# A change to a kernel

A Trainium2 kernel in raw Bass. Each change is traced through the code before it is run; then its result is given, and at the end why.

## The inputs

The reference program's inputs, by name, type and shape:

~~~text
x: float32 [64, 32, 256]
ctx_1024: float32 [64, 257, 256]
L0_xattn_Wk: float32 [256, 256]
L0_xattn_Wv: float32 [256, 256]
L0_xattn_bv: float32 [256]
L0_xattn_Wq: float32 [256, 256]
L0_xattn_bq: float32 [256]
L0_xattn_Wo: float32 [256, 256]
L0_xattn_bo: float32 [256]
L0_attn_w_qkv: float32 [256, 3072]
L0_attn_w_gate: float32 [256, 1024]
L0_attn_w_out: float32 [1024, 256]
L0_ffn_gate_w: float32 [8, 256]
L0_ffn_w1: float32 [8, 1024, 256]
L0_ffn_w2: float32 [8, 256, 1024]
L0_ffn_w3: float32 [8, 1024, 256]
~~~

## The kernel

This version passes the check below. Parts that the changes do not touch are left out, as marked.

~~~python
from contextlib import ExitStack
import numpy as np
import concourse.bass as bass
from concourse import mybir
F32 = mybir.dt.float32
F32R = mybir.dt.float32r
I32 = mybir.dt.int32
U32 = mybir.dt.uint32
ALU = mybir.AluOpType
ACT = mybir.ActivationFunctionType
AX = mybir.AxisListType
P = 128
B, T, D = 64, 32, 256
S = 257
DC = D // P
BT = P // T
NT = B // BT
KC = S // P
H, HD = 16, 64
HF = H * HD
FC = HF // P
E, HID = 8, 1024
HC = HID // P
TOP = 2
SLOT_TILES = (TOP * NT * P + E * (P - 1)) // P
SLOTS = SLOT_TILES * P
# ... lines 27 to 36 stand in the diff
C_STEP = C_IOTA + E
C_TILE = C_STEP + MAXT
# ... lines 39 to 50 stand in the diff
    c[:, C_IOTA:C_IOTA + E] = np.arange(E)
    c[:, C_STEP:C_STEP + MAXT] = P * np.arange(MAXT)
    c[:, C_TILE:C_TILE + SLOT_TILES] = np.arange(SLOT_TILES)
# ... lines 54 to 59 stand in the diff
        return
    eng.wait_ge(sem, value)
def skewed(eng, step, first, lo, hi, last):
    for t in range(first, lo):
        step(t, t % 2)
    with eng.Fori(0, (hi - lo) // 2) as i:
        for u in range(2):
            step(lo + 2 * i + u, (lo + u) % 2)
    for t in range(hi, last):
        step(t, t % 2)
def valid(t, n):
    return not isinstance(t, int) or 0 <= t < n
# ... lines 72 to 74 left out
def build(nc, ctx, a, out):
    BASE = 16512
    TOP_ADDR = 229344
# ... lines 78 to 82 left out
    at = {"low": BASE, "late": LATE_AT}
    def place(name, shape, dtype=F32, where="low"):
        n = 4
        for d in shape[1:]:
            n *= d
        t = nc.alloc_sbuf_tensor_at(name, shape, dtype, offset=at[where])
        at[where] += (n + 31) // 32 * 32
        return t
    con = place("con", [P, C_END])
# ... lines 92 to 94 left out
    half = place("half", [P, NT])
# ... lines 96 to 101 left out
    x_all = place("x_all", [P, NT, D])
    gw = place("gw", [P, DC, E])
    w_out = place("w_out", [P, FC, D])
    shared = at["low"]
    w13 = nc.alloc_sbuf_tensor_at("w13", [P, E, 2, DC, HID], F32, offset=W13_AT)
    ident = con[:, C_ID:C_ID + P]
    ones = con[:, C_ONES:C_ONES + P]
    wa_hi = nc.alloc_sbuf_tensor_at("wa_hi", [P, DC, 4 * HF], F32R, offset=TOP_ADDR - 2 * DC * 4 * HF * 4)
    wa_lo = nc.alloc_sbuf_tensor_at("wa_lo", [P, DC, 4 * HF], F32R, offset=TOP_ADDR - DC * 4 * HF * 4)
    SW = 512
    NPIECE = DC * 4 * HF // SW
    assert NPIECE == NT
    wq = place("wq", [P, DC, D], where="late")
    wk = place("wk", [P, DC, D], where="late")
    wv = place("wv", [P, DC, D], where="late")
    wo = place("wo", [P, DC, D], where="late")
    stage = place("stage", [P, 2, SW], where="late")
    ctx_n = place("ctx_n", [P, 2, BT, KC, D], where="late")
    ctx_t = place("ctx_t", [P, 2, BT, DC, S])
    ctx_l = place("ctx_l", [BT, 2, D])
# ... lines 122 to 128 left out
    bias = place("bias", [P, D])
    xn = place("xn", [P, 2, D])
    xnT = place("xnT", [P, 2, DC, P])
    qkT = place("qkT", [P, 2, DC, P])
    mx = place("mx", [P, 2, 1])
    nmx = place("nmx", [P, 2, 1])
    rs = place("rs", [P, 2, 1])
    rrs = place("rrs", [P, 2, 1])
    prob = place("prob", [P, 2, S + 3])
    p_last = place("p_last", [P, 2, BT])
    pT = place("pT", [P, 2, KC, P])
    pTl = place("pTl", [BT, 2, P])
    cn = place("cn", [P, D])
    cT = place("cT", [P, DC, P])
# ... lines 143 to 164 stand in the diff
    at["late"] = LATE_AT
    xn3 = place("xn3", [P, NT, D], where="late")
    assert at["late"] <= LATE_AT + EXP_BYTES
    xT3 = place("xT3", [P, 2, DC, P])
    IN_SLOTS = 4
    sc = place("sc", [P, NT, E])
    m8 = place("m8", [P, NT, 8])
    i8 = place("i8", [P, NT, 8], U32)
    i8f = place("i8f", [P, NT, 8])
    first = place("first", [P, NT, E])
    second = place("second", [P, NT, E])
    both = place("both", [P, NT, E])
# ... lines 177 to 204 left out
    hh = place("hh", [P, HC, P], F32R)
# ... lines 206 to 209 left out
    ps = ctx.enter_context(nc.psum_tensor("ps", [P, 8, 512], F32))
    xn_d = nc.dram_tensor("xn_d", ((NT + 1) * P, D), F32, kind="Internal").ap()
    def sem(name):
        return ctx.enter_context(nc.semaphore(name))
    l_con, l_wx, l_wo, l_z = (sem(n) for n in ("l_con", "l_wx", "l_wo", "l_z"))
    XQ = 4
    l_x = [sem(f"l_x{q}") for q in range(XQ)]
    l_stage = [sem("l_stage0"), sem("l_stage1")]
    l_ctxT = [sem("l_ctxT0"), sem("l_ctxT1")]
    l_ctxN = [sem("l_ctxN0"), sem("l_ctxN1")]
    l_w13 = sem("l_w13")
    s_st, s_var, s_part, s_sqrt, s_rstd, s_bvb, s_mm, s_ev, s_zero, s_split_hi, s_split_lo = (
        sem(n) for n in ("s_st", "s_var", "s_part", "s_sqrt", "s_rstd", "s_bvb", "s_mm", "s_ev", "s_zero", "s_split_hi", "s_split_lo"))
    (x_ln, x_tr, x_xnT, x_qk, x_qkT, x_sc, x_max, x_nmax, x_exp, x_plast, x_pt, x_pT, x_pv, x_norm, x_ct, x_cT,
# ... lines 224 to 233 stand in the diff
    g_keep = sem("g_keep")
    o_init = sem("o_init")
    (f_xs, f_xtr, f_xh, f_xl, f_up, f_dn, f_uhi, f_ulo, f_dhi, f_dlo, f_silu, f_h, f_t, f_hh, f_hl, f_y,
     f_st) = (sem("f_" + n) for n in (
         "xs", "xtr", "xh", "xl", "up", "dn", "uhi", "ulo", "dhi", "dlo", "silu", "h", "t", "hh", "hl",
         "y", "st"))
    f_w2 = [sem("f_w2a"), sem("f_w2b")]
    block = ctx.enter_context(nc.Block())
    X_LO, X_HI = 4, 12
    @block.sync
    def _(sp):
        for buf, name in ((wq, "Wq"), (wk, "Wk"), (wv, "Wv"), (wo, "WoT")):
            sp.dma_start(buf[:, :, :], a[name].rearrange("(c p) n -> p c n", p=P)).then_inc(l_wx, 16)
        for buf, name in ((bqc, "bq"), (bvc, "bv"), (bor, "bo")):
            sp.dma_start(buf[:, :], a[name]).then_inc(l_wx, 16)
        sp.dma_start(con[:, :], a["con"]).then_inc(l_con, 16)
        for q in range(XQ):
            n = NT // XQ
            sp.dma_start(x_all[:, q * n:(q + 1) * n, :], a["x"][:, q * n:(q + 1) * n, :]).then_inc(l_x[q], 16)
        def load(t, p):
            if not valid(t, NT):
                return
            wait(sp, x_sc, t - 1)
            sp.dma_start(ctx_t[:, p, :, :, :].rearrange("p b c s -> p (b c s)"), a["ctxT"][t, :, :]).then_inc(l_ctxT[p], 16)
            wait(sp, x_pv, t - 1)
            sp.dma_start(ctx_n[:, p, :, :, :].rearrange("p b c d -> p (b c d)"), a["ctxN"][t, :, :]).then_inc(l_ctxN[p], 16)
            sp.dma_start(ctx_l[:, p, :], a["ctxL"][t, :, :]).then_inc(l_ctxN[p], 16)
            wait(sp, s_split_lo, t - 1)
            sp.dma_start(stage[:, p, :], a["w_a"][:, bass.ds(t * SW, SW)]).then_inc(l_stage[p], 16)
        for t in range(2):
            load(t, t)
        sp.dma_start(w_out[:, :, :], a["w_out"].rearrange("(c p) n -> p c n", p=P)).then_inc(l_wo, 16)
        sp.dma_start(gw[:, :, :], a["gate"].rearrange("(c p) n -> p c n", p=P)).then_inc(l_wo, 16)
        for t in range(2, X_LO):
            load(t, t % 2)
        with sp.Fori(0, (X_HI - X_LO) // 2) as i:
            for u in range(2):
                load(X_LO + 2 * i + u, u)
        for t in range(X_HI, NT):
            load(t, t % 2)
        def load_expert(e):
# ... lines 275 to 284 stand in the diff
        sp.dma_start(out[0:NT * P, :].rearrange("(t p) d -> p t d", p=P), x_all[:, :, :]).then_inc(o_init, 16)
        for q in range(XQ):
            sp.wait_ge(g_ln, (q + 1) * NT // XQ)
            ts = slice(q * NT // XQ, (q + 1) * NT // XQ)
            sp.dma_start(xn_d[ts.start * P:ts.stop * P, :].rearrange("(t p) d -> p t d", p=P), xn3[:, ts, :]).then_inc(g_keep, 16)
        sp.wait_ge(g_keep, 16 * XQ)
        sp.wait_ge(g_tr, NT)
        load_expert(EARLY)
        def load_w2(t):
            e = sp.value_load(tile_e[0:1, bass.ds(t, 1)], min_val=0, max_val=E - 1)
            for c in range(2):
                wait(sp, f_dlo, 2 * (t - 1) + c + 1)
                sp.dma_start(w2_sb[:, c * HC // 2:(c + 1) * HC // 2, :].rearrange("p c d -> p (c d)"),
                             a["w2"][bass.ds(e, 1), :, c * HC // 2 * D:(c + 1) * HC // 2 * D].rearrange("e p n -> (e p) n")).then_inc(f_w2[c], 16)
        sp.wait_ge(r_done, 1)
        load_w2(0)
        with sp.Fori(1, SLOT_TILES) as t:
            load_w2(t)
        sp.wait_ge(f_st, 16 * SLOT_TILES)
    @block.gpsimd
    def _(pool):
# ... lines 306 to 310 left out
        hi_all = wa_hi[:, :, :].rearrange("p c n -> p (c n)")
        lo_all = wa_lo[:, :, :].rearrange("p c n -> p (c n)")
        with pool.Fori(0, NT // 2) as i:
            for p in range(2):
                t = 2 * i + p
                pool.wait_ge(x_ln, t + 1)
                row = x_all[:, bass.ds(t, 1), :].rearrange("p a d -> p (a d)")
                pool.tensor_tensor(row, row, bias[:, :], ALU.add).then_inc(x_bias, 1)
                pool.wait_ge(l_stage[p], 16 * i + 16)
                pool.tensor_copy(hi_all[:, bass.ds(t * SW, SW)], stage[:, p, :]).then_inc(s_split_hi, 1)
                pool.wait_ge(s_split_hi, t + 1)
                pool.tensor_tensor(lo_all[:, bass.ds(t * SW, SW)], stage[:, p, :],
                                   hi_all[:, bass.ds(t * SW, SW)].bitcast(F32), ALU.subtract).then_inc(s_split_lo, 1)
        def gather(t):
# ... lines 325 to 327 left out
            pool.indirect_dma_start(xs_sb[:, :], None, xn_d, bass.IndirectOffsetOnAxis(slot_row[:, t:t + 1], 0)).then_inc(f_xs, 16)
# ... lines 329 to 332 left out
        def scatter(t):
# ... lines 334 to 337 left out
            pool.indirect_dma_start(out, bass.IndirectOffsetOnAxis(slot_row[:, t:t + 1], 0), y_sb[:, :], None,
                                    compute_op=ALU.add).then_inc(f_st, 16)
# ... lines 340 to 345 left out
    def _(pe):
        def mm3(dst, l_hi, l_lo, r_hi, r_lo, first, last):
            pe.matmul(dst, l_hi, r_hi, start=first, stop=False)
            pe.matmul(dst, l_hi, r_lo, start=False, stop=False)
            return pe.matmul(dst, l_lo, r_hi, start=False, stop=last)
        pe.wait_ge(l_wx, 16 * 7)
        pe.wait_ge(l_con, 16)
        for dc in range(DC):
# ... lines 354 to 357 left out
        for dc in range(DC):
# ... lines 359 to 362 left out
        for dc in range(DC):
# ... lines 364 to 372 left out
        def tr(t, p):
# ... lines 374 to 380 left out
        def qk(t, p):
# ... lines 382 to 385 left out
            for oc in range(DC):
                for dc in range(DC):
                    m = pe.matmul(ps[:, 3, oc * P:(oc + 1) * P], m_qk[:, dc, oc * P:(oc + 1) * P], xnT[:, p, dc, :],
                                  start=dc == 0, stop=dc == DC - 1)
            m.then_inc(x_qk, 1)
        def scores(t, p):
# ... lines 392 to 396 left out
            for dc in range(DC):
                for b in range(BT):
                    m = pe.matmul(ps[b * T:(b + 1) * T, p, 0:S], qkT[:, p, dc, b * T:(b + 1) * T], ctx_t[:, p, b, dc, :],
                                  start=dc == 0, stop=dc == DC - 1, tile_position=(0, b * T))
            m.then_inc(x_sc, 1)
        def p_tr(t, p):
# ... lines 403 to 406 left out
            for kc in range(KC):
                pe.transpose(ps[:, 4, kc * P:(kc + 1) * P], prob[:, p, kc * P:(kc + 1) * P], ident)
            pe.transpose(ps[0:BT, 4, KC * P:(KC + 1) * P], p_last[:, p, :], ident).then_inc(x_pt, 1)
        def pv(t, p):
# ... lines 411 to 416 left out
            for kc in range(KC):
                for b in range(BT):
                    m = pe.matmul(ps[b * T:(b + 1) * T, 5, 0:D], pT[:, p, kc, b * T:(b + 1) * T], ctx_n[:, p, b, kc, :],
                                  start=False, stop=kc == KC - 1, tile_position=(0, b * T), skip_group_check=True)
            m.then_inc(x_pv, 1)
        def c_tr(t, p):
# ... lines 423 to 426 left out
            for dc in range(DC):
                m = pe.transpose(ps[:, 6, dc * P:(dc + 1) * P], cn[:, dc * P:(dc + 1) * P], ident)
            m.then_inc(x_ct, 1)
        def proj(t, p):
# ... lines 431 to 433 left out
            wait(pe, x_x1, t)
            for dc in range(DC):
                m = pe.matmul(ps[:, 7, 0:D], cT[:, dc, :], w_vo[:, dc, :], start=dc == 0, stop=dc == DC - 1)
            m.then_inc(x_out, 1)
        def xstep(t, p):
            scores(t, p)
            tr(t + 2, p)
            pv(t - 1, 1 - p)
            qk(t + 1, 1 - p)
            p_tr(t, p)
# ... lines 444 to 532 stand in the diff
                wait(pe, g_xT, t - 1)
                for dc in range(DC):
                    m = pe.transpose(ps[:, p, dc * P:(dc + 1) * P],
                                     xn3[:, t, dc * P:(dc + 1) * P], ident)
                m.then_inc(g_tr, 1)
            if valid(t - 1, NT):
                wait(pe, g_xT, t)
                wait(pe, g_sc, t - 2)
                for dc in range(DC):
                    m = pe.matmul(ps[:, 2 + 1 - p, 0:E], xT3[:, 1 - p, dc, :], gw[:, dc, :], start=dc == 0, stop=dc == DC - 1)
# ... lines 543 to 546 left out
        pe.matmul(ps[:, 4, 0:NT * E], con[:, C_LOW:C_LOW + P], both[:, :, :].rearrange("p t e -> p (t e)"), start=True, stop=True)
# ... lines 548 to 555 left out
        def xtr(t):
# ... lines 557 to 560 left out
            for dc in range(DC):
                m = pe.transpose(ps[:, 6, dc * P:(dc + 1) * P], xs_sb[:, dc * P:(dc + 1) * P], ident)
            m.then_inc(f_xtr, 1)
        def up(t):
# ... lines 565 to 567 left out
            for c in range(4):
                wait(pe, f_silu if c % 2 == 0 else f_h, 2 * t - 1 + c // 2)
                wait(pe, f_ulo, 4 * t + c + 1)
                for dc in range(DC):
                    cols = slice(dc * 512, (dc + 1) * 512)
                    m = mm3(ps[:, c, :], xh[:, dc, :], xl[:, dc, :], w_hi[:, c, cols], w_lo[:, c, cols],
                            dc == 0, dc == DC - 1)
                m.then_inc(f_up, 1)
        def down(t):
# ... lines 577 to 580 left out
            for c in range(HC):
                half_ = c // (HC // 2)
                if c % (HC // 2) == 0:
                    wait(pe, f_dlo, 2 * t + half_ + 1)
                cols = slice(c % (HC // 2) * D, (c % (HC // 2) + 1) * D)
                m = mm3(ps[:, 7, 0:D], hh[:, c, :], hl[:, c, :], w_hi[:, 4 + half_, cols], w_lo[:, 4 + half_, cols],
# ... lines 587 to 589 left out
        def htr(t):
# ... lines 591 to 594 left out
            for c in range(HC):
                m = pe.transpose(ps[:, 4 + c // 4, (c % 4) * P:(c % 4 + 1) * P], h_sb[:, c * P:(c + 1) * P], ident)
# ... lines 597 to 605 left out
        with pe.Fori(2, SLOT_TILES - 1) as t:
# ... lines 607 to 610 left out
    def _(act):
        act.wait_ge(s_mm, 1)
        act.activation(m_qk[:, :, :], ps[:, 0, :].rearrange("p (c d) -> p c d", c=DC), ACT.Copy).then_inc(s_ev, 1)
        act.wait_ge(s_mm, 2)
        act.activation(c_qk[:, :], ps[:, 1, 0:DC], ACT.Copy).then_inc(s_ev, 1)
        act.wait_ge(s_mm, 3)
        act.activation(w_vo[:, :, :], ps[:, 2, :].rearrange("p (c d) -> p c d", c=DC), ACT.Copy).then_inc(s_ev, 1)
        act.wait_ge(s_mm, 4)
        act.activation(bias[:, :], ps[:, 3, 0:D], ACT.Copy).then_inc(s_ev, 3)
        def deviation(n):
            act.wait_ge(s_var, n + 1)
            act.activation(rstd[n][:, :], rstd[n][:, :], ACT.Sqrt, bias=eps[:, 0:1]).then_inc(s_sqrt, 1)
        deviation(0)
        def xT_ev(t, p):
# ... lines 625 to 628 left out
            act.activation(xnT[:, p, :, :], ps[:, 2, 0:D].rearrange("p (c d) -> p c d", c=DC), ACT.Copy).then_inc(x_xnT, 1)
        def qk_ev(t, p):
# ... lines 631 to 634 left out
            for dc in range(DC):
                m = act.activation(qkT[:, p, dc, :], ps[:, 3, dc * P:(dc + 1) * P], ACT.Identity, bias=c_qk[:, dc:dc + 1])
            m.then_inc(x_qkT, 1)
        def exp(t, p):
# ... lines 639 to 642 left out
            act.activation(prob[:, p, 0:S], ps[:, p, 0:S], ACT.Exp, bias=nmx[:, p, :], scale=D ** -0.5,
                           accum_out=rs[:, p, :]).then_inc(x_exp, 1)
        def pT_ev(t, p):
# ... lines 646 to 649 left out
            act.activation(pT[:, p, :, :], ps[:, 4, 0:KC * P].rearrange("p (c d) -> p c d", c=KC), ACT.Copy)
            act.activation(pTl[:, p, :], ps[0:BT, 4, KC * P:(KC + 1) * P], ACT.Copy).then_inc(x_pT, 1)
        def cT_ev(t, p):
            if not valid(t, NT):
                return
            wait(act, x_ct, t + 1)
            wait(act, x_out, t)
            act.activation(cT[:, :, :], ps[:, 6, 0:D].rearrange("p (c d) -> p c d", c=DC), ACT.Copy).then_inc(x_cT, 1)
        def xstep(t, p):
            xT_ev(t + 2, p)
            exp(t, p)
            qk_ev(t + 1, 1 - p)
            pT_ev(t, p)
# ... lines 663 to 698 stand in the diff
            wait(act, g_mm, t - 1)
            act.activation(xT3[:, p, :, :], ps[:, p, 0:D].rearrange("p (c d) -> p c d", c=DC), ACT.Copy).then_inc(g_xT, 1)
        skewed(act, gstep, 0, 4, NT, NT)
        act.wait_ge(r_d, 1)
        act.activation(e1[:, :], dv[:, :], ACT.Exp).then_inc(r_e1, 1)
        def up_hi(t, cs, e):
            if not valid(t, SLOT_TILES):
                return
            for c in cs:
                wait(act, f_up, 4 * (t - 1) + c + 1)
                act.activation(w_hi[:, c, :].rearrange("p (c n) -> p c n", c=DC),
                               w13[:, bass.ds(e, 1), c % 2, :, c // 2 * 512:(c // 2 + 1) * 512].rearrange("p a c n -> p (a c) n"),
                               ACT.Copy).then_inc(f_uhi, 1)
        def down_hi(t):
            if not valid(t, SLOT_TILES):
                return
            for c in range(2):
# ... lines 716 to 718 left out
                act.activation(w_hi[:, 4 + c, :], src, ACT.Copy).then_inc(f_dhi, 1)
# ... lines 720 to 725 left out
        def x_hi(t):
# ... lines 727 to 730 left out
            act.activation(xh[:, :, :], ps[:, 6, 0:D].rearrange("p (c d) -> p c d", c=DC), ACT.Copy).then_inc(f_xh, 1)
        def y_ev(t):
# ... lines 733 to 736 left out
            act.activation(y_sb[:, :], ps[:, 7, 0:D], ACT.Identity, scale=slot_w[:, bass.ds(t, 1)]).then_inc(f_y, 1)
        def h_hi(t):
# ... lines 739 to 741 left out
            act.activation(hh[:, :, :], ps[:, 4:6, :].rearrange("p a (c d) -> p (a c) d", c=4), ACT.Copy).then_inc(f_hh, 1)
        def expert(t):
            return act.value_load(tile_e[0:1, bass.ds(t, 1)], min_val=0, max_val=E - 1) if valid(t, SLOT_TILES) else None
# ... lines 745 to 767 left out
    def _(dve):
        def row(t):
            return x_all[:, bass.ds(t, 1), :].rearrange("p a d -> p (a d)")
        def stats_of(t, n, done):
            dve.bn_stats(bn6[n][:, bass.ds(t, 1), :].rearrange("p a d -> p (a d)"), row(t)).then_inc(done, 1)
        def variance(n, done):
            even, odd = (lambda k: bn6[n][:, :, k]), (lambda k: bn6[n][:, :, 3 + k])
            dve.wait_ge(done, NT)
            dve.tensor_tensor(mean[n][:, :], even(1), odd(1), ALU.add).then_inc(s_part, 1)
            dve.tensor_tensor(half[:, :], even(1), odd(1), ALU.subtract).then_inc(s_part, 1)
            dve.tensor_tensor(rstd[n][:, :], even(2), odd(2), ALU.add).then_inc(s_part, 1)
            dve.wait_ge(s_part, 7 * n + 3)
            dve.tensor_scalar(mean[n][:, :], mean[n][:, :], 0.5, None, ALU.mult).then_inc(s_part, 1)
            dve.tensor_scalar(half[:, :], half[:, :], 0.5, None, ALU.mult).then_inc(s_part, 1)
            dve.wait_ge(s_part, 7 * n + 5)
            dve.tensor_tensor(sq[:, :], half[:, :], half[:, :], ALU.mult).then_inc(s_part, 1)
            dve.tensor_scalar(rstd[n][:, :], rstd[n][:, :], 1.0 / D, None, ALU.mult).then_inc(s_part, 1)
            dve.wait_ge(s_part, 7 * n + 7)
            dve.tensor_tensor(rstd[n][:, :], rstd[n][:, :], sq[:, :], ALU.add).then_inc(s_var, 1)
            dve.wait_ge(s_sqrt, n + 1)
            dve.reciprocal(rstd[n][:, :], rstd[n][:, :]).then_inc(s_rstd, 1)
            dve.wait_ge(s_rstd, n + 1)
        def normed(dst, t, n, done):
            dve.tensor_scalar(dst, row(t), mean[n][:, bass.ds(t, 1)], rstd[n][:, bass.ds(t, 1)],
                              ALU.subtract, ALU.mult).then_inc(done, 1)
        dve.memset(eps[:, :], LN_EPS)
        for q in range(XQ):
            dve.wait_ge(l_x[q], 16)
            for t in range(q * NT // XQ, (q + 1) * NT // XQ):
                stats_of(t, 0, s_st)
        dve.wait_ge(l_wx, 16 * 7)
        dve.wait_ge(l_con, 16)
        for ec in range(DC):
            dve.tensor_scalar(bvb[:, ec, :], ones, bvc[:, ec:ec + 1], None, ALU.mult).then_inc(s_bvb, 1)
        variance(0, s_st)
        def ln(t, p):
# ... lines 804 to 807 left out
        def maxes(t, p):
# ... lines 809 to 813 left out
            dve.tensor_scalar(nmx[:, p, :], mx[:, p, :], -(D ** -0.5), None, ALU.mult).then_inc(x_nmax, 1)
        def last_row(t, p):
# ... lines 816 to 818 left out
            dve.reciprocal(rrs[:, p, :], rs[:, p, :])
            dve.tensor_scalar(p_last[:, p, :], con[:, C_BATCH:C_BATCH + BT], prob[:, p, S - 1:S], None,
                              ALU.mult).then_inc(x_plast, 1)
        def norm(t, p):
# ... lines 823 to 827 left out
            dve.tensor_scalar(cn[:, :], ps[:, 5, 0:D], rrs[:, p, :], None, ALU.mult).then_inc(x_norm, 1)
        def x1(t, p):
# ... lines 830 to 833 left out
            dve.tensor_tensor(row(t), ps[:, 7, 0:D], row(t), ALU.add).then_inc(x_x1, 1)
        def xstep(t, p):
            maxes(t, p)
            last_row(t, p)
            norm(t - 1, 1 - p)
            x1(t - 2, p)
            if valid(t - 2, NT):
                wait(dve, x_x1, t - 1)
            ln(t + 3, 1 - p)
            if valid(t - 2, NT):
# ... lines 844 to 928 stand in the diff
            for c in cs:
                wait(dve, f_uhi, 4 * t + c + 1)
                dve.tensor_tensor(w_lo[:, c, :].rearrange("p (c n) -> p c n", c=DC),
                                  w13[:, bass.ds(e, 1), c % 2, :, c // 2 * 512:(c // 2 + 1) * 512].rearrange("p a c n -> p (a c) n"),
# ... lines 933 to 941 stand in the diff
                return
            normed(xn3[:, bass.ds(t, 1), :].rearrange("p a d -> p (a d)"), t, 2, g_ln)
        def pick(t, p):
            if not valid(t, NT):
                return
            wait(dve, g_mm, t + 1)
            dve.tensor_copy(sc[:, bass.ds(t, 1), :].rearrange("p a n -> p (a n)"), ps[:, 2 + p, 0:E]).then_inc(g_sc, 1)
        def gstep(t, p):
            g_lns(t + 2, p)
            pick(t, p)
        skewed(dve, gstep, -2, 4, NT - 2, NT)
        dve.wait_ge(g_sc, NT)
        for t in range(NT):
            dve.max(m8[:, t, :], sc[:, t, :]).then_inc(g_max, 1)
        dve.wait_ge(g_max, NT)
        for t in range(NT):
            dve.max_index(i8[:, t, :], m8[:, t, :], sc[:, t, :]).then_inc(g_idx, 1)
# ... lines 959 to 966 left out
        iota = con[:, C_IOTA:C_IOTA + E].rearrange("p (a e) -> p a e", a=1).to_broadcast([P, NT, E])
        for k, dst in enumerate((first, second)):
            link(dve.tensor_tensor(dst[:, :, :], i8f[:, :, k:k + 1].to_broadcast([P, NT, E]), iota, ALU.is_equal))
        dve.tensor_tensor(both[:, :, :], first[:, :, :], second[:, :, :], ALU.add).then_inc(r_sum, 1)
# ... lines 971 to 975 left out
        link(dve.tensor_scalar(dv[:, :], e1[:, :], 1.0, None, ALU.add))
        link(dve.reciprocal(top_w[:, 0, :], dv[:, :]))
        link(dve.tensor_tensor(top_w[:, 1, :], e1[:, :], top_w[:, 0, :], ALU.mult))
# ... lines 979 to 981 left out
        for d in (1, 2, 4, 8):
            link(dve.tensor_tensor(scan[1 - cur][:, 8:, :], scan[cur][:, 8:, :], scan[cur][:, 8 - d:8 - d + NT, :], ALU.add))
# ... lines 984 to 986 left out
        link(dve.tensor_tensor(cmp[:, :, :], total.rearrange("p (e a) -> p e a", a=1).to_broadcast([P, E, MAXT]),
                               con[:, C_STEP:C_STEP + MAXT].rearrange("p (a m) -> p a m", a=1).to_broadcast([P, E, MAXT]),
# ... lines 989 to 991 left out
        for d in (1, 2, 4):
            link(dve.tensor_tensor(tiles[1 - cur][:, 4:], tiles[cur][:, 4:], tiles[cur][:, 4 - d:4 - d + E], ALU.add))
            cur = 1 - cur
        end = tiles[cur]
        link(dve.tensor_tensor(cmp2[:, :, :], con[:, C_TILE:C_TILE + SLOT_TILES].rearrange("p (t a) -> p t a", a=1).to_broadcast([P, SLOT_TILES, E]),
                               end[:, 4:].rearrange("p (a e) -> p a e", a=1).to_broadcast([P, SLOT_TILES, E]), ALU.is_ge))
# ... lines 998 to 1000 left out
        link(dve.tensor_tensor(slot[:, :, :], ps[:, 4, 0:NT * E].rearrange("p (t e) -> p t e", e=E), seen[:, 7:7 + NT, :], ALU.add))
        link(dve.scalar_tensor_tensor(slot[:, :, :], end[:, 3:3 + E].rearrange("p (a e) -> p a e", a=1).to_broadcast([P, NT, E]),
                                      float(P), slot[:, :, :], ALU.mult, ALU.add))
        for k, chosen in enumerate((first, second)):
            link(dve.tensor_tensor(prod[:, :, :], chosen[:, :, :], slot[:, :, :], ALU.mult))
# ... lines 1006 to 1017 left out
        for k in range(TOP):
            half_ = slice(k * NT, (k + 1) * NT)
# ... lines 1020 to 1033 left out
        dve.scalar_tensor_tensor(slot_row[:, :], ps[:, 6, 0:SLOT_TILES], -1.0, spare[:, :], ALU.add, ALU.add).then_inc(r_done, 1)
# ... lines 1035 to 1041 left out
        def times(t, j):
# ... lines 1043 to 1046 left out
            cols = slice(j * 512, (j + 1) * 512)
            dve.tensor_tensor(h_sb[:, cols], h_sb[:, cols], ps[:, 2 * j + 1, :], ALU.mult).then_inc(f_h, 1)
# ... lines 1049 to 1110 left out
~~~

## The check

Each version is built for the chip and then run in the instruction-level simulator with its race detector on. The run must end, and the outputs must be finite and agree with the reference within bounds. A version can fail by a data race, a semaphore race, a deadlock, NaN or inf, wrong values, a read of memory that it has not written, or a refusal by the build. The simulator fills memory that was never written with NaN and refuses most reads of bytes that still belong to an earlier tile. The race detector takes semaphore waits and drains, with what follows from them, as order. Queue order serves between TensorE's matmuls and transposes, except in the row-tile case below; on another engine it does not order a compute instruction's write after an earlier compute instruction's read, whatever the distance. It also counts as data races, when nothing orders them, two engines on one PSUM bank and 32-partition quadrant, reads included; two matmuls from different row tiles of one tiling mode into one bank and quadrant; and two Pool instructions in which different Q7 cores both read or both write the same 16 partitions, the cores being counted from each operand's start partition. A wait on an engine's compute instruction covers its earlier compute instructions. Most reads of SBUF or PSUM bytes last written under another tensor's name are refused, padding included.

## Change 1, to the kernel above

~~~diff
--- before.py
+++ after.py
@@ -27,10 +27,10 @@
 MAXT = NT
 LN_EPS = 1e-5
 DEN_EPS = 1e-6
-V1 = HD + 1
 C_ID = 0
 C_MASK = C_ID + P
-C_LOW = C_MASK + P
+C_TWOS = C_MASK + T
+C_LOW = C_TWOS + P
 C_ONES = C_LOW + P
 C_BATCH = C_ONES + P
 C_IOTA = C_BATCH + BT
@@ -39,12 +39,14 @@
 C_I128 = C_TILE + SLOT_TILES
 C_ID1 = C_I128 + P
 C_SPARE1 = C_ID1 + NT
-C_END = C_SPARE1 + 1
+C_EPS2 = C_SPARE1 + 1
+C_END = C_EPS2 + 1
 def constants():
     c = np.zeros((P, C_END), np.float32)
     p = np.arange(P)
     c[:, C_ID:C_ID + P] = p[:, None] == p[None, :]
-    c[:, C_MASK:C_MASK + P] = (p[:, None] // T == p[None, :] // T) & (p[:, None] <= p[None, :])
+    c[:, C_MASK:C_MASK + T] = p[:, None] % T <= np.arange(T)[None, :]
+    c[:, C_TWOS:C_TWOS + P] = 2.0 * (p[:, None] // T == p[None, :] // T)
     c[:, C_LOW:C_LOW + P] = p[:, None] < p[None, :]
     c[:, C_ONES:C_ONES + P] = 1.0
     c[:, C_BATCH:C_BATCH + BT] = p[:, None] // T == np.arange(BT)[None, :]
@@ -54,6 +56,7 @@
     c[:, C_I128:C_I128 + P] = p[None, :]
     c[:, C_ID1:C_ID1 + NT] = p[:, None] + P * np.arange(NT)[None, :] + 1
     c[:, C_SPARE1] = p + NT * P + 1
+    c[:, C_EPS2] = 2.0 * DEN_EPS
     return c
 def wait(eng, sem, value):
     if isinstance(value, int) and value <= 0:
@@ -143,22 +146,18 @@
     zero = place("zero", [P, D])
     assert at["low"] <= W13_AT and at["late"] <= TOP_ADDR - 2 * DC * 4 * HF * 4, (at, W13_AT)
     at["low"], at["late"] = shared, LATE_AT
-    q_pad = place("q_pad", [P, FC, 2, 2, P], where="late")
-    att = place("att", [P, 2, H, P], where="late")
+    att = place("att", [P, 2, FC, 2, T], where="late")
+    den = place("den", [P, 2, FC * 2 * T], where="late")
+    neg = place("neg", [P, 2, 512], where="late")
+    ex = place("ex", [P, 2, 512], where="late")
+    xn2 = place("xn2", [P, 2, D], where="late")
     assert at["late"] <= TOP_ADDR - 2 * DC * 4 * HF * 4
+    qT = place("qT", [P, FC, 2 * P])
     kT = place("kT", [P, FC, 2 * P])
     xT_hi = place("xT_hi", [P, DC, 2 * P], F32R)
     xT_lo = place("xT_lo", [P, DC, 2 * P], F32R)
-    VW = H * V1 + P - V1
-    v_one = place("v_one", [P, 2, VW])
-    eg = place("eg", [P, 2, HF])
-    o_sb = place("o_sb", [P, 2, HF])
-    oT = place("oT", [P, FC, P])
-    ex = place("ex", [P, 2, 512])
-    xn2 = place("xn2", [P, 2, D])
-    dn = place("dn", [P, 2, 4, 1])
-    rdn = place("rdn", [P, 2, 4, 1])
-    gn = place("gn", [P, 2, 4, HD])
+    v_sb = place("v_sb", [P, 2, HF])
+    goT = place("goT", [P, 2, FC, 2 * P])
     assert at["low"] <= W13_AT, (at, W13_AT)
     PC = 1024
     at["low"] = experts_at + 10 * PC * 4
@@ -224,10 +223,10 @@
      x_out, x_bias, x_x1, x_bn) = (sem("x_" + n) for n in (
          "ln", "tr", "xnT", "qk", "qkT", "sc", "max", "nmax", "exp", "plast", "pt", "pT", "pv", "norm", "ct", "cT",
          "out", "bias", "x1", "bn"))
-    (a_init, a_ln, a_tr, a_hi, a_lo, a_qk, a_e, a_emin, a_qku, a_vg, a_vgu, a_sc, a_scu, a_av, a_dn, a_gn, a_rdn,
-     a_avu, a_ot, a_oT, a_y, a_x2, a_bn) = (sem("a_" + n) for n in (
-         "init", "ln", "tr", "hi", "lo", "qk", "e", "emin", "qk_used", "vg", "vg_used", "sc", "sc_used", "av", "dn",
-         "gn", "rdn", "av_used", "ot", "oT", "y", "x2", "bn"))
+    (a_ln, a_tr, a_hi, a_lo, a_qk, a_neg, a_e, a_qku, a_gt, a_gtu, a_v, a_vu, a_sc, a_att, a_den, a_de, a_rec, a_norm,
+     a_num, a_o, a_y, a_x2, a_bn) = (sem("a_" + n) for n in (
+         "ln", "tr", "hi", "lo", "qk", "neg", "e", "qk_used", "gate", "gate_used", "v", "v_used", "sc", "att", "den",
+         "de", "rec", "norm", "num", "o", "y", "x2", "bn"))
     g_ln, g_tr, g_xT, g_mm, g_sc, g_max, g_idx, r_step, r_d, r_e1, r_sum, r_in, r_tab, r_map, r_done = (
         sem(n) for n in ("g_ln", "g_tr", "g_xT", "g_mm", "g_sc", "g_max", "g_idx", "r_step", "r_d", "r_e1",
                          "r_sum", "r_in", "r_tab", "r_map", "r_done"))
@@ -275,10 +274,11 @@
             sp.dma_start(w13[:, e, :, :, :].rearrange("p w c h -> p (w c h)"), a["w13"][e, :, :]).then_inc(l_w13, 16)
         for e in range(EARLY):
             load_expert(e)
-        sp.wait_ge(a_vg, 8 * NT // 2)
+        sp.wait_ge(a_v, 4 * NT // 2)
         for e in range(E // 2, E):
             load_expert(e)
-        sp.wait_ge(a_av, 8 * NT // 2)
+        sp.wait_ge(a_num, NT // 2)
+        sp.wait_ge(a_o, BT * NT // 2)
         for e in range(EARLY + 1, E // 2):
             load_expert(e)
         sp.wait_ge(a_x2, NT)
@@ -444,89 +444,106 @@
             c_tr(t - 1, 1 - p)
             proj(t - 2, p)
         skewed(pe, xstep, -2, X_LO, X_HI, NT + 2)
+        NR = NT // 2
         def a_trs(r):
+            if not valid(r, NR):
+                return
             wait(pe, a_ln, 2 * r + 2)
-            wait(pe, a_lo, r)
+            wait(pe, a_o, 4 * r - 4)
             for dc in range(DC):
                 for s in range(2):
-                    m = pe.transpose(ps[:, 4, dc * 2 * P + s * P:dc * 2 * P + (s + 1) * P],
+                    m = pe.transpose(ps[:, 7, dc * 2 * P + s * P:dc * 2 * P + (s + 1) * P],
                                      xn2[:, s, dc * P:(dc + 1) * P], ident)
             m.then_inc(a_tr, 1)
-        def a_qks(r):
-            wait(pe, a_lo, r + 1)
-            for n in range(8):
+        def across(bank, f):
+            for half in range(2):
+                cols = slice(f + half * P, f + (half + 1) * P)
+                for dc in range(DC):
+                    m = mm3(ps[:, bank, half * 2 * P:(half + 1) * 2 * P], wa_hi[:, dc, cols], wa_lo[:, dc, cols],
+                            xT_hi[:, dc, :], xT_lo[:, dc, :], dc == 0, dc == DC - 1)
+            return m
+        def a_qks(r, ns):
+            for n in ns:
                 if n < 4:
-                    wait(pe, a_avu, 8 * r + n - 3)
+                    wait(pe, a_vu, 4 * (r - 1) + n + 1)
                 else:
                     wait(pe, a_qku, 8 * r + n - 3)
-                for half in range(2):
-                    f = (2 * n + half) * P
-                    for dc in range(DC):
-                        m = mm3(ps[:, n % 4, half * 2 * P:(half + 1) * 2 * P], wa_hi[:, dc, f:f + P], wa_lo[:, dc, f:f + P],
-                                xT_hi[:, dc, :], xT_lo[:, dc, :], dc == 0, dc == DC - 1)
-                m.then_inc(a_qk, 1)
-        def a_vgs(r):
-            for n in range(8):
-                s, j = n // 4, n % 4
-                wait(pe, a_qku if n < 4 else a_vgu, 8 * r + (n + 5 if n < 4 else n - 3))
+                across(n % 4, (n % 2) * HF + (n // 2) * 2 * P).then_inc(a_qk, 1)
+        def a_gates(r):
+            for n in range(4):
+                wait(pe, a_qku, 8 * r + n + 5)
+                across(n, 3 * HF + n * 2 * P).then_inc(a_gt, 1)
+        def a_values(r):
+            for n in range(4):
+                s, j = n // 2, n % 2
+                wait(pe, a_gtu, 4 * r + n + 1)
                 f = 2 * HF + j * 512
                 for dc in range(DC):
-                    m = mm3(ps[:, n % 4, :], xT_hi[:, dc, s * P:(s + 1) * P], xT_lo[:, dc, s * P:(s + 1) * P],
+                    m = mm3(ps[:, n, :], xT_hi[:, dc, s * P:(s + 1) * P], xT_lo[:, dc, s * P:(s + 1) * P],
                             wa_hi[:, dc, f:f + 512], wa_lo[:, dc, f:f + 512], dc == 0, dc == DC - 1)
-                m.then_inc(a_vg, 1)
+                m.then_inc(a_v, 1)
         def a_scores(r):
-            for n in range(8):
-                s, m4 = n // 4, n % 4
-                wait(pe, a_vgu if n < 4 else a_scu, 8 * r + (n + 5 if n < 4 else n - 3))
-                for half in range(2):
-                    c = 2 * m4 + half
-                    m = pe.matmul(ps[:, n % 4, half * 2 * P:(half + 1) * 2 * P], kT[:, c, s * P:(s + 1) * P],
-                                  q_pad[:, c, :, s, :], start=True, stop=True)
-                m.then_inc(a_sc, 1)
-        def a_values(r, s):
-            for n in range(4 * s, 4 * s + 4):
-                if n < 4:
-                    wait(pe, a_scu, 8 * r + n + 5)
-                else:
-                    wait(pe, a_avu, 8 * r + n - 3)
-                    wait(pe, a_scu, 8 * r + 8)
-                for q in range(4):
-                    h = 4 * (n % 4) + q
-                    m = pe.matmul(ps[:, n % 4, q * P:(q + 1) * P], att[:, s, h, :], v_one[:, s, V1 * h:V1 * h + P],
-                                  start=True, stop=True)
-                m.then_inc(a_av, 1)
-        def a_otr(r, s):
-            wait(pe, a_avu, 8 * r + 4 * s + 4)
-            wait(pe, a_oT, 2 * r + s)
-            for c in range(FC):
-                m = pe.transpose(ps[:, 5 + c // 4, (c % 4) * P:(c % 4 + 1) * P], o_sb[:, s, c * P:(c + 1) * P], ident)
-            m.then_inc(a_ot, 1)
-        def a_proj(r, s):
-            wait(pe, a_oT, 2 * r + s + 1)
-            wait(pe, a_x2, 2 * r + s)
-            for c in range(FC):
-                m = pe.matmul(ps[:, 7, 0:D], oT[:, c, :], w_out[:, c, :], start=c == 0, stop=c == FC - 1)
-            m.then_inc(a_y, 1)
-        def astep(r, more=True):
-            a_qks(r)
-            a_vgs(r)
-            a_scores(r)
-            a_values(r, 0)
-            a_values(r, 1)
-            a_otr(r, 0)
-            if more:
-                a_trs(r + 1)
-            a_proj(r, 0)
-            a_otr(r, 1)
-            a_proj(r, 1)
+            wait(pe, a_qku, 8 * r + 8)
+            wait(pe, a_o, 4 * r)
+            for s in range(2):
+                for c in range(FC):
+                    for b in range(BT):
+                        tok = slice(s * P + b * T, s * P + (b + 1) * T)
+                        for h in range(2):
+                            rows = slice(h * HD, (h + 1) * HD)
+                            m = pe.matmul(ps[b * T:(b + 1) * T, 4 + h, (s * FC + c) * T:(s * FC + c + 1) * T],
+                                          kT[rows, c, tok], qT[rows, c, tok], start=True, stop=True,
+                                          tile_position=(h * HD, b * T))
+            m.then_inc(a_sc, 1)
+        def a_dens(r):
+            wait(pe, a_att, 2 * r + 2)
+            for s in range(2):
+                pe.matmul(ps[:, 4 + s, :], con[:, C_TWOS:C_TWOS + P], att[:, s, :, :, :].rearrange("p c h t -> p (c h t)"),
+                          start=True, stop=True).then_inc(a_den, 1)
+        def a_nums(r):
+            wait(pe, a_norm, 2 * r + 2)
+            wait(pe, a_x2, 2 * r)
+            wait(pe, a_vu, 4 * r + 4)
+            for s in range(2):
+                for c in range(FC):
+                    for h in range(2):
+                        for b in range(BT):
+                            rows = slice(b * T, (b + 1) * T)
+                            m = pe.matmul(ps[h * HD:(h + 1) * HD, 4 + b, (2 * c + s) * T:(2 * c + s + 1) * T],
+                                          v_sb[rows, s, (2 * c + h) * HD:(2 * c + h + 1) * HD], att[rows, s, c, h, :],
+                                          start=True, stop=True, tile_position=(b * T, h * HD))
+            m.then_inc(a_num, 1)
+        def a_proj(r, u):
+            wait(pe, a_o, 4 * r + 4)
+            for s in range(2):
+                for c in range(FC):
+                    m = pe.matmul(ps[:, 6, s * D:(s + 1) * D], goT[:, u, c, s * P:(s + 1) * P], w_out[:, c, :],
+                                  start=c == 0, stop=c == FC - 1)
+                m.then_inc(a_y, 1)
+        def astep(r, u):
+            now, before = valid(r, NR), valid(r - 1, NR)
+            if now:
+                wait(pe, a_lo, r + 1)
+                a_qks(r, range(0, 2))
+            if before:
+                a_dens(r - 1)
+            if now:
+                a_qks(r, range(2, 8))
+                a_gates(r)
+            if before:
+                a_nums(r - 1)
+            if now:
+                a_values(r)
+            a_trs(r + 1)
+            if before:
+                a_proj(r - 1, 1 - u)
+            if now:
+                a_scores(r)
         a_trs(0)
         pe.wait_ge(s_split_lo, NPIECE)
         pe.wait_ge(l_wo, 32)
-        pe.wait_ge(a_init, 2)
-        astep(0)
-        with pe.Fori(1, NT // 2 - 1) as r:
-            astep(r)
-        astep(NT // 2 - 1, False)
+        for r in range(NR + 1):
+            astep(r, r % 2)
         def gstep(t, p):
             if valid(t, NT):
                 wait(pe, g_ln, t + 1)
@@ -663,36 +680,46 @@
             cT_ev(t - 1, 1 - p)
         skewed(act, xstep, -2, X_LO, X_HI, NT + 1)
         deviation(1)
+        NR = NT // 2
         def a_hi_ev(r):
+            if not valid(r, NR):
+                return
             wait(act, a_tr, r + 1)
-            act.activation(xT_hi[:, :, :], ps[:, 4, :].rearrange("p (c d) -> p c d", c=DC), ACT.Copy).then_inc(a_hi, 1)
-        def a_ot_ev(r, s):
-            wait(act, a_ot, 2 * r + s + 1)
-            wait(act, a_y, 2 * r + s)
-            act.activation(oT[:, :, :], ps[:, 5:7, :].rearrange("p a (c d) -> p (a c) d", c=4), ACT.Copy).then_inc(a_oT, 1)
-        def astep(r, more=True):
-            for n in range(8):
+            wait(act, a_v, 4 * r)
+            act.activation(xT_hi[:, :, :], ps[:, 7, :].rearrange("p (c d) -> p c d", c=DC), ACT.Copy).then_inc(a_hi, 1)
+        def elu_parts(r, ns):
+            for n in ns:
                 wait(act, a_qk, 8 * r + n + 1)
+                wait(act, a_e, 8 * r + n - 1)
+                act.activation(neg[:, n % 2, :], ps[:, n % 4, :], ACT.Relu, scale=-1.0).then_inc(a_neg, 1)
+                wait(act, a_neg, 8 * r + n + 1)
                 wait(act, a_qku, 8 * r + n - 1)
-                act.activation(ex[:, n % 2, :], ps[:, n % 4, :], ACT.Exp).then_inc(a_e, 1)
-            for n in range(8):
-                s, j = n // 4, n % 4
-                wait(act, a_vg, 8 * r + n + 1)
-                if j < 2:
-                    dst = v_one[:, s, j * 8 * V1:(j + 1) * 8 * V1].rearrange("p (h c) -> p h c", c=V1)[:, :, 0:HD]
-                    act.activation(dst, ps[:, n % 4, :].rearrange("p (h c) -> p h c", c=HD), ACT.Copy).then_inc(a_vgu, 1)
-                else:
-                    act.activation(eg[:, s, (j - 2) * 512:(j - 1) * 512], ps[:, n % 4, :], ACT.Sigmoid).then_inc(a_vgu, 1)
-            a_ot_ev(r, 0)
-            if more:
-                a_hi_ev(r + 1)
-            a_ot_ev(r, 1)
+                act.activation(ex[:, n % 2, :], neg[:, n % 2, :], ACT.Exp, scale=-1.0).then_inc(a_e, 1)
+        def den_ev(r):
+            for s in range(2):
+                wait(act, a_den, 2 * r + s + 1)
+                act.activation(den[:, s, :], ps[:, 4 + s, :], ACT.Identity, bias=con[:, C_EPS2:C_EPS2 + 1]).then_inc(a_de, 1)
+        def astep(r, u):
+            now, before = valid(r, NR), valid(r - 1, NR)
+            if now:
+                elu_parts(r, range(0, 2))
+            if before:
+                den_ev(r - 1)
+            if now:
+                elu_parts(r, range(2, 8))
+                for n in range(4):
+                    wait(act, a_gt, 4 * r + n + 1)
+                    wait(act, a_y, 2 * (r - 1))
+                    act.activation(goT[:, u, 2 * n:2 * n + 2, :].rearrange("p c n -> p (c n)"), ps[:, n, :], ACT.Tanh,
+                                   scale=0.5).then_inc(a_gtu, 1)
+                for n in range(4):
+                    s, j = n // 2, n % 2
+                    wait(act, a_v, 4 * r + n + 1)
+                    wait(act, a_num, r)
+                    act.activation(v_sb[:, s, j * 512:(j + 1) * 512], ps[:, n, :], ACT.Copy).then_inc(a_vu, 1)
+            a_hi_ev(r + 1)
         a_hi_ev(0)
-        act.wait_ge(a_init, 2)
-        astep(0)
-        with act.Fori(1, NT // 2 - 1) as r:
-            astep(r)
-        astep(NT // 2 - 1, False)
+        skewed(act, astep, 0, 1, NR - 1, NR + 1)
         deviation(2)
         def gstep(t, p):
             wait(act, g_tr, t + 1)
@@ -844,85 +871,87 @@
                 stats_of(t - 2, 1, x_bn)
         skewed(dve, xstep, -3, X_LO, X_HI, NT + 2)
         variance(1, x_bn)
+        NR = NT // 2
         def a_lns(r):
+            if not valid(r, NR):
+                return
             wait(dve, a_tr, r)
             for s in range(2):
                 normed(xn2[:, s, :], 2 * r + s, 1, a_ln)
         def a_lo_ev(r):
+            if not valid(r, NR):
+                return
             wait(dve, a_hi, r + 1)
-            dve.tensor_tensor(xT_lo[:, :, :], ps[:, 4, :].rearrange("p (c d) -> p c d", c=DC), xT_hi[:, :, :].bitcast(F32),
+            dve.tensor_tensor(xT_lo[:, :, :], ps[:, 7, :].rearrange("p (c d) -> p c d", c=DC), xT_hi[:, :, :].bitcast(F32),
                               ALU.subtract).then_inc(a_lo, 1)
-        def elus(r):
-            for n in range(8):
-                if n == 7:
-                    wait(dve, a_x2, 2 * r)
-                wait(dve, a_e, 8 * r + n + 1)
-                dve.tensor_scalar(ex[:, n % 2, :], ex[:, n % 2, :], 1.0, None, ALU.min).then_inc(a_emin, 1)
-                dve.wait_ge(a_emin, 8 * r + n + 1)
-                if n < 4:
-                    for hh in range(2):
-                        lo, hi = hh * HD, (hh + 1) * HD
-                        m = dve.scalar_tensor_tensor(
-                            q_pad[lo:hi, 2 * n:2 * n + 2, hh, :, :].rearrange("p c s t -> p c (s t)"),
-                            ps[lo:hi, n % 4, :].rearrange("p (c n) -> p c n", c=2), 0.0,
-                            ex[lo:hi, n % 2, :].rearrange("p (c n) -> p c n", c=2), ALU.max, ALU.add)
-                else:
-                    c = 2 * (n - 4)
-                    m = dve.scalar_tensor_tensor(kT[:, c:c + 2, :].rearrange("p c n -> p (c n)"), ps[:, n % 4, :], 0.0,
-                                                 ex[:, n % 2, :], ALU.max, ALU.add)
-                m.then_inc(a_qku, 1)
         def masks(r):
-            mask = con[:, C_MASK:C_MASK + P].rearrange("p (a t) -> p a t", a=1).to_broadcast([P, 4, P])
-            for n in range(8):
-                s, m4 = n // 4, n % 4
-                wait(dve, a_sc, 8 * r + n + 1)
-                dve.tensor_tensor(att[:, s, 4 * m4:4 * m4 + 4, :], ps[:, n % 4, :].rearrange("p (h t) -> p h t", h=4),
-                                  mask, ALU.mult).then_inc(a_scu, 1)
-        def gates(r, s):
-            for n in range(4 * s, 4 * s + 4):
-                b = n % 2
-                wait(dve, a_avu, 8 * r + n - 1)
-                wait(dve, a_av, 8 * r + n + 1)
-                num = ps[:, n % 4, :].rearrange("p (h t) -> p h t", h=4)
-                g4 = slice((n % 4) * 4 * HD, (n % 4 + 1) * 4 * HD)
-                dve.tensor_scalar(dn[:, b, :, :], num[:, :, HD:V1], DEN_EPS, None, ALU.add).then_inc(a_dn, 1)
-                dve.tensor_tensor(gn[:, b, :, :], eg[:, s, g4].rearrange("p (h t) -> p h t", h=4), num[:, :, 0:HD],
-                                  ALU.mult).then_inc(a_gn, 1)
-                dve.wait_ge(a_dn, 8 * r + n + 1)
-                dve.reciprocal(rdn[:, b, :, :], dn[:, b, :, :]).then_inc(a_rdn, 1)
-                dve.wait_ge(a_gn, 8 * r + n + 1)
-                dve.wait_ge(a_rdn, 8 * r + n + 1)
-                dve.tensor_tensor(o_sb[:, s, g4].rearrange("p (h t) -> p h t", h=4), gn[:, b, :, :],
-                                  rdn[:, b, :, :].to_broadcast([P, 4, HD]), ALU.mult).then_inc(a_avu, 1)
+            mask = con[:, C_MASK:C_MASK + T].rearrange("p (a b t) -> p a b t", a=1, b=1).to_broadcast([P, 2, FC, T])
+            wait(dve, a_sc, r + 1)
+            for h in range(2):
+                dve.tensor_tensor(att[:, :, :, h, :], ps[:, 4 + h, :].rearrange("p (s c t) -> p s c t", s=2, c=FC), mask,
+                                  ALU.mult).then_inc(a_att, 1)
+        def elu(r, n):
+            if not valid(r, NR):
+                return
+            wait(dve, a_e, 8 * r + n + 1)
+            wait(dve, a_sc, r)
+            dst = kT if n % 2 else qT
+            dve.scalar_tensor_tensor(dst[:, n // 2 * 2:n // 2 * 2 + 2, :].rearrange("p c n -> p (c n)"), ps[:, n % 4, :], 0.0,
+                                     ex[:, n % 2, :], ALU.max, ALU.add).then_inc(a_qku, 1)
+        def recip(r, k):
+            if not valid(r, NR):
+                return
+            s, half_ = k // 2, slice(k % 2 * 256, (k % 2 + 1) * 256)
+            wait(dve, a_de, 2 * r + s + 1)
+            dve.reciprocal(den[:, s, half_], den[:, s, half_]).then_inc(a_rec, 1)
+        def norm_att(r):
+            for s in range(2):
+                wait(dve, a_rec, 4 * r + 2 * s + 2)
+                a = att[:, s, :, :, :].rearrange("p c h t -> p (c h t)")
+                dve.tensor_tensor(a, a, den[:, s, :], ALU.mult).then_inc(a_norm, 1)
+        def gated(r, u):
+            wait(dve, a_num, r + 1)
+            for b in range(BT):
+                g = goT[:, u, :, :].rearrange("p c (s b t) -> p (c s) b t", s=2, b=BT)[:, :, b, :]
+                num = ps[:, 4 + b, :].rearrange("p (n t) -> p n t", t=T)
+                dve.scalar_tensor_tensor(g, g, 1.0, num, ALU.add, ALU.mult).then_inc(a_o, 1)
         def x2(r, s):
             t = 2 * r + s
             wait(dve, a_y, t + 1)
-            dve.tensor_tensor(row(t), ps[:, 7, 0:D], row(t), ALU.add).then_inc(a_x2, 1)
-        def astep(r, more=True):
-            elus(r)
-            if valid(r - 1, NT):
+            dve.tensor_tensor(row(t), ps[:, 6, s * D:(s + 1) * D], row(t), ALU.add).then_inc(a_x2, 1)
+        def astep(r, u):
+            before = valid(r - 1, NR)
+            if before:
+                masks(r - 1)
+            elu(r, 0)
+            elu(r, 1)
+            recip(r - 1, 0)
+            elu(r, 2)
+            recip(r - 1, 1)
+            elu(r, 3)
+            elu(r, 4)
+            recip(r - 1, 2)
+            elu(r, 5)
+            elu(r, 6)
+            recip(r - 1, 3)
+            elu(r, 7)
+            if before:
+                norm_att(r - 1)
+            a_lns(r + 1)
+            if before:
+                gated(r - 1, 1 - u)
+            a_lo_ev(r + 1)
+            if before:
                 for s in range(2):
+                    x2(r - 1, s)
+                for s in range(2):
+                    wait(dve, a_x2, 2 * (r - 1) + s + 1)
                     stats_of(2 * (r - 1) + s, 2, a_bn)
-            if more:
-                a_lns(r + 1)
-            masks(r)
-            gates(r, 0)
-            gates(r, 1)
-            if more:
-                a_lo_ev(r + 1)
-            x2(r, 0)
-            x2(r, 1)
-        a_lns(0)
         dve.wait_ge(s_split_lo, NPIECE)
         dve.wait_ge(l_z, 32)
-        dve.memset(q_pad[:, :, :, :, :].rearrange("p c h s t -> p (c h s t)"), 0.0).then_inc(a_init, 1)
-        dve.memset(v_one[:, :, :].rearrange("p s w -> p (s w)"), 1.0).then_inc(a_init, 1)
-        dve.wait_ge(a_init, 2)
+        a_lns(0)
         a_lo_ev(0)
-        astep(0)
-        with dve.Fori(1, NT // 2 - 1) as r:
-            astep(r)
-        astep(NT // 2 - 1, False)
+        skewed(dve, astep, 0, 1, NR - 1, NR + 1)
         def up_lo(t, cs, e):
             if not valid(t, SLOT_TILES):
                 return
@@ -933,9 +962,6 @@
                                   w_hi[:, c, :].bitcast(F32).rearrange("p (c n) -> p c n", c=DC), ALU.subtract).then_inc(f_ulo, 1)
         def expert(t):
             return dve.value_load(tile_e[0:1, bass.ds(t, 1)], min_val=0, max_val=E - 1) if valid(t, SLOT_TILES) else None
-        dve.wait_ge(a_x2, NT)
-        for s in range(2):
-            stats_of(NT - 2 + s, 2, a_bn)
         variance(2, a_bn)
         def g_lns(t, p):
             if not valid(t, NT):
~~~

### Trace

1. Hunks in order.
- Constants: V1 goes. C_MASK shrinks to T=32 columns; C_TWOS (128 columns) and C_EPS2 (1 column) are new; `con` grows by 33 columns, 132 bytes.
- Placement: `q_pad`, `v_one`, `eg`, `o_sb`, `oT`, `dn`, `rdn` and `gn` go. `att` is reshaped. `den`, `neg`, `qT`, `v_sb` and `goT` are new. `ex` and `xn2` move to "late".
- Semaphores: the a_* set is renamed.
- SP: waits become a_v, a_num and a_o.
- PE: transposes use bank 7; q/k, gates and values use banks 0-3; scores and dens use 4-5; nums use 4-7; the projection uses both halves of bank 6.
- ACT: Relu/Exp, den_ev, Tanh into goT, and the v_sb copy.
- DVE: masks, elu, recip, norm_att, gated, x2 and stats, skewed by one round.

2. Space. Late: att 4096, den 4096, neg 4096, ex 4096, xn2 2048, in all 18432 bytes, against at least 32768 for the old q_pad and att. Low: qT 8192, kT 8192, xT 4096, v_sb 8192, goT 16384, in all 45056. The removed low set, with kT and xT, was about 47 KiB or more. Neither region grows beyond its old use, apart from 132 bytes in `con`.

3. Columns of w_a. `(n % 2) * HF + (n // 2) * 2 * P` gives q at 0, 256, 512, 768 for even n and k at 1024 and up for odd n. `dst = kT if n % 2 else qT` with chunks n//2*2 matches. Gates sit at 3*HF and values at 2*HF, as in the old v/g order.

4. Are banks 0-3 reused safely?
- Round r, n=4: waits a_qku 8r+1, which is elu 0; bank 0 is free, and the ACT reads precede it through a_e.
- Gates n=0: waits 8r+5, elu 4.
- Values n: waits a_gtu 4r+n+1.
- Next round, n=0: waits a_vu 4r+1.

Each wait names the last reader of that bank.

5. ELU. `neg` = relu(-x), and `ex` = exp(-neg) = min(exp x, 1), plus max(x, 0): same function. ACT waits a_neg before reading neg, and a_qku 8r+n-1 before reusing ex[n%2]. qT and kT are overwritten only after `wait(dve, a_sc, r)`, that is, after scores(r-1).

6. Scores. K=64 rows at h*64, M=32 at b*32, bank 4+h. Different row tiles go to different banks, so the row-tile rule holds. Columns (s*8+c)*32 end at 512. `masks` reads s, c, t with key p%32 <= t and writes att[s,c,h,t]. Masks wait a_sc r+1, the end of all scores.

7. Dens and nums. dens wait a_att 2r+2, then write bank 4 and bank 5, each with its own increment, so ACT reading bank 4 meets only writes to bank 5. TWOS gives 2*sum and the bias adds 2*eps. Gate: (1+tanh(x/2))*num/(2*den) equals sigmoid*num/den, so the values agree. Nums put row tile b in bank 4+b and columns (2c+s)*32; `gated` reads (c s) in that order. Bank 6 is free through a_x2 2r. Bank 7 is free through the a_lo wait at the round's start. Banks 4 and 5 are free through a_norm, a_rec and a_de.

8. goT and v_sb reuse. At r=2, Tanh waits a_y 2, so proj(0) is done with buffer 0. The v_sb copy at r waits a_num r, so nums(r-1) is done. Both close.

9. Can the skew deadlock? Middle round r=3. PE does qks 0-1, dens(2), the remaining qks, gates, nums(2), values(3), trs(4), proj(2), scores(3). ACT does elu 0-1, den_ev(2), elu 2-7, tanh, v copies, hi(4). DVE does masks(2), elus with recips, norm, lns(4), gated(2), lo(4), x2(2). trs(4) needs a_ln 10 and a_o 12; DVE lns(4) needs only a_tr 4, and gated(2) raises a_o to 12. hi(4) needs a_tr 5 and a_v 16, both reached before proj. No cycle appears. Round 8 skips the current part and drains round 7; a_x2 reaches 16.

10. Is bank 6 safe in the projection? PE:
`for s in range(2): for c in range(FC): m = pe.matmul(ps[:, 6, s * D:(s + 1) * D], ...)` and, inside the s loop, `m.then_inc(a_y, 1)`. No wait stands between s=0 and s=1.
DVE: `wait(dve, a_y, t + 1)` with t=2r+s, then `ps[:, 6, s * D:(s + 1) * D]` is read. For r=0: a_y becomes 1 after the eighth s=0 matmul; x2(0,0) then reads bank 6, columns 0-255, on all four quadrants. PE meanwhile issues eight s=1 matmuls into bank 6, columns 256-511, same quadrants. The s=1 writes wait on nothing from DVE, and the read waits only for a_y>=1.

11. Could something else on DVE order that read after s=1? Its preceding waits are a_num and, in a_lo_ev(1+1), a_hi, which follows a_tr. In PE order those precede proj(0). Neither covers the s=1 matmuls. In the old code the second projection waited `a_x2, 2 * r + s`, which closed this; that wait is gone. The Trainium skill's PSUM page says disjoint columns of one bank and quadrant still collide between TensorE and VectorE. The check counts this as a data race. It recurs in all eight rounds.

12. Remaining places, briefly. Bank 7: trs(r+1) waits a_o 4r, after the whole of gated(r-1), so it closes. xn2 in late is first written after `s_split_lo, NPIECE`, now placed before a_lns(0). The stats waits on a_x2 order row(t) on DVE. LATE_AT and EXP_BYTES are left out, so expert overlap cannot be computed; SP does wait for a_v, then a_num and a_o.

13. Weighing. The arithmetic, the other banks and the deadlock question close. The open pair is the x2(r,0) read of bank 6 against the s=1 projection matmuls, unordered on every schedule from round 0 on. It should be reported as a PSUM bank data race before any value comparison. The forecast is B.

Verdict before the run: it fails with a data race (chance of passing: 4 in 100).

### Result

The version failed with a data race.

~~~text
PsumBankConflict: PSUM bank conflict (core 0): DVE READ(ps) and the earlier PE WRITE(ps) both use PSUM bank 6, partitions 0-31, and nothing orders them: the earlier instruction is PE instruction #1117 and engine DVE is only synchronized with PE instructions through #1109.
Prior Instruction I-1952 :  PE Matmult out=[dt.float32@ps_set+3328:[[4096, 128], [1, 256]]] in=[dt.float32@w_out_67_set+1792:[[2048, 128], [1, 256]], dt.float32@goT_111_set+1920:[[4096, 128], [1, 128]]] start_tensor_calc=False stop_tensor_calc=True tile_size=(128, 128) tile_position=(0, 0)  update:S[a_y]++1
Current Instruction I-6915 : DVE TensorTensor out=[dt.float32@x_all_65_set:R[DVE_tmp_6920][[4096, 128], [1, 256]]] in=[dt.float32@ps_set+3072:[[4096, 128], [1, 256]], dt.float32@x_all_65_set:R[DVE_tmp_6920][[4096, 128], [1, 256]]] op=AluOpType.add  update:S[a_x2]++1
~~~

## Trying a fix

Steps 10 and 11 found it. PE I-1952 ends the s=1 group (`ps_set+3328` is bank 6, column 256); DVE I-6915 reads column 0 (`+3072`). `wait(dve, a_y, t + 1)` reaches only PE #1109, not #1117. Counting both groups before either read suffices.

~~~diff
--- before.py
+++ after.py
@@ -918,5 +918,5 @@
         def x2(r, s):
             t = 2 * r + s
-            wait(dve, a_y, t + 1)
+            wait(dve, a_y, 2 * r + 2)
             dve.tensor_tensor(row(t), ps[:, 6, s * D:(s + 1) * D], row(t), ALU.add).then_inc(a_x2, 1)
         def astep(r, u):
~~~

Both `x2` reads now wait for `a_y` at 2r+2, the end of both projection groups. The s=1 matmuls wait on nothing from DVE, so no cycle arises, and eight rounds still raise `a_y` to 16. The next round's nums wait for `a_x2` 2r+2 before writing bank 6. Space and values are unchanged. The remaining risk is a later fault hidden by this one, in the left-out lines or the expert overlap; the other printed bank handovers close. Chance of passing: 87 in 100.

The patched version passed the check.

The run confirms that the race on bank 6 is gone under this check; the patched version was not run on a chip. The patch cures the fault by ordering the s=0 read after both halves, and gives up only that forbidden overlap. The forecast's "wait on nothing from DVE" is too broad: `wait(pe, a_o, 4 * r + 4)` precedes both halves, but `gated` raises it before `x2`. In place of the patch, a PE wait on `a_x2` at 2r+1 between the halves would also serve.

## Why change 1 failed

TensorE writes and VectorE reads are kept apart by PSUM bank and 32-partition quadrant, not by column; the stated check and the Trainium skill's PSUM page both say so. The kernel before the change kept both projections in bank 7 and protected them with `wait(pe, a_x2, 2 * r + s)`.

The kernel can also fail on a chip where the accesses overlap in time: the PSUM page gives `PSUM_COLLISION`, status 1004 and wrong data for colliding reads (not run).

The trace in hindsight. The trace's forecast was right. Step 10 decided it, by placing the `a_y` increment inside the `s` loop. Its sentence that the s=1 writes "wait on nothing from DVE" is false as written: they follow the `a_o` wait at the head of `a_proj`, which does not cover the later `x2` read. Step 11 confirmed it: the `a_num` and `a_hi` waits reach only PE work issued before `proj(0)`. The patched version settles for this check the doubts on space, ELU, bank reuse in 0-3 and 4-7, and the skewed round order, since the patch changes only the count in the `a_y` wait of `x2`. Step 12 left the expert overlap open on left-out lines (`LATE_AT`, `EXP_BYTES`), and the pass shows no fault there.

To carry over. When a change packs two results into one PSUM bank and keeps an increment per half, check whether the reader of the first half is ordered against the TensorE writes of the second. Disjoint columns do not separate them, because bank and quadrant decide.
